# A change to a kernel

A Trainium2 kernel in Tile for eight cores. Each change is traced through the code before it is run; then its result is given, and at the end why.

## The inputs

From the reference program:

~~~python
kernel_name = 'mk_flamingo_gated_d1_seqx_r4_629428'
~~~

The reference program's inputs, by name, type and shape, before any split over the cores:

~~~text
x: bfloat16 [32, 256, 256]
ctx_2048: bfloat16 [32, 77, 512]
g_xattn: bfloat16 [1]
g_ffn: bfloat16 [1]
L0_xattn_w_qkv: bfloat16 [768, 256]
L0_xattn_w_proj: bfloat16 [256, 256]
L0_xattn_b_proj: bfloat16 [256]
L0_ffn_router_gate: bfloat16 [256, 8]
L0_ffn_gate_w: bfloat16 [8, 256, 1024]
L0_ffn_up_w: bfloat16 [8, 256, 1024]
L0_ffn_down_w: bfloat16 [8, 1024, 256]
~~~

## The kernel

This version passes the check below. Lines that stand in the diff are not repeated here, as marked.

~~~python
import concourse.bass as bass
import concourse.tile as tile
from concourse import mybir
BF = mybir.dt.bfloat16
F32 = mybir.dt.float32
I32 = mybir.dt.int32
U32 = mybir.dt.uint32
AF = mybir.ActivationFunctionType
ALU = mybir.AluOpType
AX = mybir.AxisListType
ALL = [list(range(8))]
MESH = ("core_a", "core_b", "hbm")
NB, NQ, NCX, NH = 4, 256, 77, 16
ROW = 129
CAP = 256
OOB = 1 << 20
def input_shard_spec():
    return {"x": (MESH, None, None), "ctx_2048": (MESH, None, None)}
def kernel(tc, ins, outs):
    nc = tc.nc
    x, ctx = ins["x"], ins["ctx_2048"]
    wqkv, wproj, bproj = ins["L0_xattn_w_qkv"], ins["L0_xattn_w_proj"], ins["L0_xattn_b_proj"]
    rgate, gw, uw, dw = ins["L0_ffn_router_gate"], ins["L0_ffn_gate_w"], ins["L0_ffn_up_w"], ins["L0_ffn_down_w"]
    out = outs[0]
    xd = [nc.dram_tensor(f"xd{h}", [8 * 512, ROW], I32) for h in range(2)]
    y2 = [nc.dram_tensor(f"y2{h}", [1024, 256], BF) for h in range(2)]
    from contextlib import ExitStack
# ... lines 28 to 51 stand in the diff
        for d in shape[1:]:
            n *= d
        t = t[:, 0:n]
# ... lines 55 to 60 stand in the diff
    cx = at.tile([128, NB, 512], BF, name="cx")
    gb = cs.tile([1, 2], BF, name="gb")
    bp = cs.tile([1, 256], BF, name="bp")
# ... lines 64 to 71 stand in the diff
    nc.scalar.dma_start(out=bp[:], in_=bproj[:].unsqueeze(0))
    nc.scalar.dma_start(out=rg[:], in_=rgate[:, :].rearrange("(k p) e -> p k e", p=128))
    NE = 6
    def load_expert(pool, e):
        g = pool.tile([128, 2, 1024], BF, name=f"wg{e}")
        u = pool.tile([128, 2, 1024], BF, name=f"wu{e}")
        d = pool.tile([128, 8, 256], BF, name=f"wd{e}")
        nc.sync.dma_start(out=g[:], in_=gw[e].rearrange("(k p) i -> p k i", p=128))
        nc.sync.dma_start(out=u[:], in_=uw[e].rearrange("(k p) i -> p k i", p=128))
        nc.sync.dma_start(out=d[:], in_=dw[e].rearrange("(k p) c -> p k c", p=128))
        return g, u, d
# ... lines 83 to 219 stand in the diff
                s = bigt()
                for gg in range(2):
                    for kt in range(2):
                        for jj in range(2):
# ... lines 224 to 234 stand in the diff
                h = 4 * g + j
                for kt in range(2):
                    c = ((g % 2) * 2 + kt) * 128
                    nc.tensor.matmul(o[:, h], lhsT=ps[:, j // 2, g // 2, j % 2, c:c + 128], rhs=vb[:, kt, h], start=kt == 0, stop=False)
                nc.tensor.matmul(o[:, h], lhsT=pc[0:NCX, j // 2, j % 2, g * 128:(g + 1) * 128], rhs=vb[0:NCX, 2, h], start=False, stop=True)
        rc = aw.tile([128, 16, 1], F32, name="rc")
        nc.vector.reciprocal(rc[:], o[:, :, 16:17])
        on = aw.tile([128, 16, 16], BF, name="on")
        nc.vector.tensor_tensor(on[:], o[:, :, 0:16], rc[:].to_broadcast([128, 16, 16]), ALU.mult)
        onf = on[:].rearrange("p h d -> p (h d)")
        pt = misc([128, 2, 128], BF)
        for k in range(2):
            nc.tensor.transpose(pt[:, k], onf[:, k * 128:(k + 1) * 128], ident[:])
        oT = aw.tile([128, 2, 128], BF, name="oT")
        nc.vector.tensor_copy(oT[:], pt[:])
        pp = misc([128, 256], F32)
        for k in range(2):
# ... lines 252 to 257 stand in the diff
        for o in done:
            tc.declare_no_dep(i, o, reason="distinct rows")
        done.append(i)
    def after(inst, done):
        for o in done:
# ... lines 263 to 318 stand in the diff
        z = wk.tile([128, 4, 1], F32, name="z")
        nc.vector.tensor_reduce(out=z[:, :, 0], in_=d[:], axis=AX.X, op=ALU.add)
        nc.vector.tensor_scalar(z[:], z[:], 1e-9, 1.0, ALU.mult, ALU.add)
        nc.vector.tensor_tensor(z[:], z[:], d[:, :, 1:2], ALU.add)
# ... lines 323 to 368 stand in the diff
            yt = wk.tile([128, 2, 256], BF, name="yt", bufs=4)
            ld = nc.sync.dma_start(out=yt[:], in_=y2[h][i * 256:(i + 1) * 256, :].rearrange("(k p) c -> p k c", p=128))
            after(ld, ydone[h])
            a = wk.tile([128, 256], F32, name="acc")
            nc.vector.scalar_tensor_tensor(out=a[:], in0=yt[:, 0], scalar=wts[h][:, i, 0:1], in1=x1[:, 2 * i + h], op0=ALU.mult, op1=ALU.add)
            nc.vector.scalar_tensor_tensor(out=fin[:, i], in0=yt[:, 1], scalar=wts[h][:, i, 1:2], in1=a[:], op0=ALU.mult, op1=ALU.add)
        with tc.collective(replica_groups=ALL, shared_outs=[every[h][:]], sems=1) as cc:
            (recv,) = cc.sems
            inc = cc.remote_dma_broadcast_einops(every[h][:].rearrange("p r i c -> p r (i c)"), fin[:].rearrange("p i c -> p (i c)"), remote_sem=recv, repeat="R p f -> S p R f")
# ... lines 378 to 395 stand in the diff
~~~

## The check

Each version is built for the chip and then run in the instruction-level simulator with its race detector on. The run must end, and the outputs must be finite and agree with the reference within bounds. A version can fail by a data race, a semaphore race, a deadlock, NaN or inf, wrong values, a read of memory that it has not written, or a refusal by the build. The simulator fills memory that was never written with NaN and refuses most reads of bytes that still belong to an earlier tile. Tile gives a tile its slot at its first write; tiles of one tag take their slots in the order in which the code first writes them, while other ready work may be reordered; a deadlock over slots is found when the kernel is built. The race detector takes semaphore waits and drains, with what follows from them, as order. Queue order serves between TensorE's matmuls and transposes, except in the row-tile case below; on another engine it does not order a compute instruction's write after an earlier compute instruction's read, whatever the distance. It also counts as data races, when nothing orders them, two engines on one PSUM bank and 32-partition quadrant, reads included; two matmuls from different row tiles of one tiling mode into one bank and quadrant; and two Pool instructions in which different Q7 cores both read or both write the same 16 partitions, the cores being counted from each operand's start partition. A wait on an engine's compute instruction covers its earlier compute instructions. Most reads of SBUF or PSUM bytes last written under another tensor's name are refused, padding included.

## Change 1, to the kernel above

~~~diff
--- before.py
+++ after.py
@@ -28,24 +28,22 @@
     es = ExitStack()
     cs = es.enter_context(tc.tile_pool(name="cs", bufs=1))
     wk = es.enter_context(tc.tile_pool(name="wk", bufs=2))
-    big = es.enter_context(tc.tile_pool(name="big", bufs=1, space=bass.MemoryType.PSUM))
-    msc = es.enter_context(tc.tile_pool(name="msc", bufs=1, space=bass.MemoryType.PSUM))
+    psm = es.enter_context(tc.tile_pool(name="psm", bufs=1, space=bass.MemoryType.PSUM))
     ats = ExitStack()
     at = ats.enter_context(tc.tile_pool(name="at", bufs=1))
     aw = ats.enter_context(tc.tile_pool(name="aw", bufs=2))
-    bigs = [big.tile([128, 2, 512], F32, name=f"bg{i}") for i in range(3)]
-    miscs = [msc.tile([128, 512], F32, name=f"ms{i}") for i in range(2)]
-    sgs = [cs.tile([128, 2, CAP], BF, name=f"sg{i}") for i in range(3)]
-    for t in miscs + sgs + bigs:
-        nc.vector.memset(t[:], 0.0)
-    turn = {"big": 0, "misc": 0, "sg": 0}
+    bigs = [psm.tile([128, 2, 512], F32, name=f"bg{i}") for i in range(2)]
+    ones_ = [psm.tile([128, 512], F32, name=f"ms{i}") for i in range(4)]
+    kinds = {"big": bigs, "sco": ones_[0:2], "misc": ones_[2:4], "gu": None}
+    turn = {k: 0 for k in kinds}
+    turn["sg"] = 0
     def take(kind, tiles):
         turn[kind] += 1
         return tiles[turn[kind] % len(tiles)]
     def bigt():
         return take("big", bigs)
-    def misc(shape, dt):
-        t = take("misc", miscs)[:]
+    def bank(kind, shape, dt):
+        t = take(kind, kinds[kind])[:]
         if dt != F32:
             t = t.bitcast(dt)
         n = 1
@@ -55,6 +53,10 @@
         if len(shape) == 3:
             t = t.rearrange("p (a b) -> p a b", a=shape[1])
         return t
+    def misc(shape, dt):
+        return bank("misc", shape, dt)
+    def sco(shape, dt):
+        return bank("sco", shape, dt)
     xb = cs.tile([128, 8, 256], BF, name="xb")
     wqn = at.tile([128, 6, 256], BF, name="wqn")
     wpn = at.tile([128, 2, 256], BF, name="wpn")
@@ -64,8 +66,8 @@
     rg = cs.tile([128, 2, 8], BF, name="rg")
     nc.sync.dma_start(out=xb[:, 0:2], in_=x[0:1].rearrange("b (q p) c -> p (b q) c", p=128))
     nc.scalar.dma_start(out=wqn[:], in_=wqkv[:, :].rearrange("(m p) c -> p m c", p=128))
-    nc.sync.dma_start(out=cx[0:NCX], in_=ctx[:, :, :].rearrange("b s d -> s b d"))
     nc.sync.dma_start(out=xb[:, 2:8], in_=x[1:4].rearrange("b (q p) c -> p (b q) c", p=128))
+    nc.scalar.dma_start(out=cx[0:NCX], in_=ctx[:, :, :].rearrange("b s d -> s b d"))
     nc.scalar.dma_start(out=gb[:, 0:1], in_=ins["g_xattn"][:].unsqueeze(0))
     nc.scalar.dma_start(out=gb[:, 1:2], in_=ins["g_ffn"][:].unsqueeze(0))
     nc.scalar.dma_start(out=wpn[:], in_=wproj[:, :].rearrange("(m p) c -> p m c", p=128))
@@ -83,137 +85,124 @@
     ident = cs.tile([128, 128], BF, name="ident")
     upper = cs.tile([128, 128], BF, name="upper")
     ones = cs.tile([128, 128], BF, name="ones")
+    mhalf = cs.tile([128, 8], F32, name="mhalf")
+    onef = cs.tile([1, 128], F32, name="onef")
+    wqT = at.tile([128, 2, 4, 4, 32], BF, name="wqT")
+    wkT = at.tile([128, 2, 4, 4, 32], BF, name="wkT")
+    nc.vector.memset(wqT[:], 0.0)
+    nc.vector.memset(wkT[:], 0.0)
+    nc.vector.memset(onef[:], 1.0)
     nc.gpsimd.memset(ones[:], 1.0)
     nc.gpsimd.affine_select(out=ident[:], in_=ones[:], compare_op=ALU.is_equal, fill=0.0, base=0, pattern=[[-1, 128]], channel_multiplier=1)
-    nc.gpsimd.affine_select(out=upper[:], in_=ones[:], compare_op=ALU.is_gt, fill=0.0, base=0, pattern=[[1, 128]], channel_multiplier=-1)
-    iota8 = cs.tile([128, 8], F32, name="iota8")
-    iota512 = cs.tile([128, 8], F32, name="iota512")
-    nc.gpsimd.iota(iota8[:], pattern=[[1, 8]], base=0, channel_multiplier=0, allow_small_or_imprecise_dtypes=True)
-    nc.gpsimd.iota(iota512[:], pattern=[[512, 8]], base=0, channel_multiplier=0, allow_small_or_imprecise_dtypes=True)
-    mhalf = cs.tile([128, 1], F32, name="mhalf")
     nc.gpsimd.memset(mhalf[:], -0.5)
-    blank = at.tile([128, 4, ROW], I32, name="blank")
-    nc.gpsimd.memset(blank[:], 0)
-    nc.gpsimd.memset(blank[:, :, 128:129], OOB)
-    for h in range(2):
-        for e in range(8):
-            nc.gpsimd.dma_start(out=xd[h][e * 512:(e + 1) * 512, :].rearrange("(c p) w -> p c w", p=128), in_=blank[:])
-    rows = [[[cs.tile([128, ROW], I32, name=f"row{h}{i}{k}") for k in range(2)] for i in range(4)] for h in range(2)]
-    for h in range(2):
-        for i in range(4):
-            for k in range(2):
-                nc.gpsimd.iota(rows[h][i][k][:, 128:129], pattern=[[0, 1]], base=i * 256 + k * 128, channel_multiplier=1)
-    W = [load_expert(cs, e) for e in range(NE)]
-    gt = cs.tile([1, 2], F32, name="gt")
-    nc.scalar.activation(gt[:], gb[:], AF.Tanh)
-    onef = cs.tile([1, 128], F32, name="onef")
-    nc.vector.memset(onef[:], 1.0)
-    tgp = misc([128, 2], F32)
-    nc.tensor.matmul(tgp[:], lhsT=onef[:], rhs=gt[:], start=True, stop=True)
-    tg = cs.tile([128, 2], F32, name="tg")
-    nc.vector.tensor_copy(tg[:], tgp[:])
-    wqT = at.tile([128, 2, 4, 4, 32], BF, name="wqT")
-    wkT = at.tile([128, 2, 4, 4, 32], BF, name="wkT")
-    wvT = at.tile([128, 2, 256], BF, name="wvT")
-    wpT = at.tile([128, 2, 256], BF, name="wpT")
-    nc.vector.memset(wqT[:], 0.0)
-    nc.vector.memset(wkT[:], 0.0)
-    for m in range(6):
-        pt = misc([128, 2, 128], BF)
-        for k in range(2):
-            nc.tensor.transpose(pt[:, k], wqn[:, m, k * 128:(k + 1) * 128], ident[:])
-        src = pt[:].rearrange("p k (g j d) -> p k g j d", g=2, j=4)
-        if m < 2:
-            for k in range(2):
-                nc.scalar.mul(wqT[:, k, 2 * m:2 * m + 2, :, 0:16], src[:, k], 0.25)
-        elif m < 4:
-            for k in range(2):
-                nc.vector.tensor_copy(wkT[:, k, 2 * (m - 2):2 * (m - 2) + 2, :, 0:16], src[:, k])
-        else:
-            nc.scalar.copy(wvT[:, :, (m - 4) * 128:(m - 3) * 128], pt[:])
-    for m in range(2):
-        pt = misc([128, 2, 128], BF)
-        for k in range(2):
-            nc.tensor.transpose(pt[:, k], wpn[:, m, k * 128:(k + 1) * 128], ident[:])
-        nc.scalar.copy(wpT[:, :, m * 128:(m + 1) * 128], pt[:])
+    cp = at.tile([128, NB, 16, 32], BF, name="cp")
+    nc.gpsimd.memset(cp[:], 0.0)
+    nc.gpsimd.memset(cp[:, :, :, 16:17], 1.0)
+    V = [at.tile([128, 3, 16, 17], BF, name=f"V{b}") for b in range(NB)]
+    for b in range(NB):
+        nc.gpsimd.memset(V[b][:, :, :, 16:17], 1.0)
+    NMP = 3
+    mpad = [at.tile([128, 4, 4, 32], BF, name=f"mpad{i}") for i in range(NMP)]
+    for i in range(NMP):
+        nc.gpsimd.memset(mpad[i][:], 0.0)
     oc = cs.tile([128, 1], F32, name="oc")
     nc.vector.tensor_reduce(out=oc[:], in_=ident[:].rearrange("p (j d) -> p j d", d=32)[:, :, 16], axis=AX.X, op=ALU.add)
     x1 = cs.tile([128, 8, 256], F32, name="x1")
-    mall = [cs.tile([128, 4, 2, 8], BF, name=f"mall{h}") for h in range(2)]
-    msum = [cs.tile([128, 4, 8], BF, name=f"msum{h}") for h in range(2)]
-    lgs = [cs.tile([128, 4, 8], F32, name=f"lg{h}") for h in range(2)]
-    mx8 = [cs.tile([128, 4, 8], F32, name=f"mx{h}") for h in range(2)]
-    def norm_scale(src):
-        st = wk.tile([128, 6], F32, name="st")
-        nc.vector.bn_stats(st[:], src)
-        mv = wk.tile([128, 2], F32, name="mv")
-        nc.vector.bn_aggr(mv[:], st[:])
-        nc.vector.tensor_scalar(mv[:, 1:2], mv[:, 1:2], 1e-5, None, ALU.add)
-        rs = wk.tile([128, 1], F32, name="rs")
-        nc.gpsimd.tensor_tensor(rs[:], mv[:, 1:2], mhalf[:], ALU.pow)
-        return mv, rs
     xnT = at.tile([128, 2, 1024], BF, name="xnT")
     qT = at.tile([128, 4, 1024], BF, name="qT")
     kT = [at.tile([128, 4, 336], BF, name=f"kT{b}") for b in range(NB)]
-    V = [at.tile([128, 3, 16, 17], BF, name=f"V{b}") for b in range(NB)]
-    mpad = [at.tile([128, 4, 4, 32], BF, name=f"mpad{i}") for i in range(2)]
-    for i in range(2):
-        nc.gpsimd.memset(mpad[i][:], 0.0)
-    for b in range(NB):
+    wvT = at.tile([128, 2, 256], BF, name="wvT")
+    wpT = at.tile([128, 2, 256], BF, name="wpT")
+    tg = cs.tile([128, 2], F32, name="tg")
+    def norm_scales(srcs, pool, name):
+        n = len(srcs)
+        st = pool.tile([128, n, 6], F32, name="st" + name, bufs=1)
+        mv = pool.tile([128, n, 2], F32, name="mv" + name, bufs=1)
+        for i, s in enumerate(srcs):
+            nc.vector.bn_stats(st[:, i], s)
+        for i in range(n):
+            nc.vector.bn_aggr(mv[:, i], st[:, i])
+        nc.vector.tensor_scalar(mv[:, :, 1:2], mv[:, :, 1:2], 1e-5, None, ALU.add)
+        nc.gpsimd.tensor_tensor(mv[:, :, 1], mv[:, :, 1], mhalf[:, 0:n], ALU.pow)
+        return mv
+    def weights(ms):
+        for m in ms:
+            pt = misc([128, 2, 128], BF)
+            for k in range(2):
+                nc.tensor.transpose(pt[:, k], wqn[:, m, k * 128:(k + 1) * 128], ident[:])
+            src = pt[:].rearrange("p k (g j d) -> p k g j d", g=2, j=4)
+            if m < 2:
+                for k in range(2):
+                    nc.scalar.mul(wqT[:, k, 2 * m:2 * m + 2, :, 0:16], src[:, k], 0.25)
+            elif m < 4:
+                for k in range(2):
+                    nc.vector.tensor_copy(wkT[:, k, 2 * (m - 2):2 * (m - 2) + 2, :, 0:16], src[:, k])
+            else:
+                nc.scalar.copy(wvT[:, :, (m - 4) * 128:(m - 3) * 128], pt[:])
+    def weights_proj():
+        for m in range(2):
+            pt = misc([128, 2, 128], BF)
+            for k in range(2):
+                nc.tensor.transpose(pt[:, k], wpn[:, m, k * 128:(k + 1) * 128], ident[:])
+            nc.scalar.copy(wpT[:, :, m * 128:(m + 1) * 128], pt[:])
+    def normed(b, mv, i0):
+        pt = misc([128, 2, 2, 128], BF) if False else bank("misc", [128, 512], BF).rearrange("p (k q n) -> p k q n", k=2, q=2)
         for qt in range(2):
             t = 2 * b + qt
-            mv, rs = norm_scale(xb[:, t])
             xn = aw.tile([128, 256], BF, name="xn")
-            nc.vector.tensor_scalar(xn[:], xb[:, t], mv[:, 0:1], rs[:], ALU.subtract, ALU.mult)
-            pt = misc([128, 2, 128], BF)
-            for k in range(2):
-                nc.tensor.transpose(pt[:, k], xn[:, k * 128:(k + 1) * 128], ident[:])
-            nc.scalar.copy(xnT[:, :, t * 128:(t + 1) * 128], pt[:])
+            nc.vector.tensor_scalar(xn[:], xb[:, t], mv[:, i0 + qt, 0:1], mv[:, i0 + qt, 1:2], ALU.subtract, ALU.mult)
+            for k in range(2):
+                nc.tensor.transpose(pt[:, k, qt], xn[:, k * 128:(k + 1) * 128], ident[:])
+        nc.scalar.copy(xnT[:, :, b * 256:(b + 1) * 256].rearrange("p k (q n) -> p k q n", q=2), pt)
+    def prep_ctx(b):
+        nc.vector.tensor_copy(cp[0:NCX, b, :, 0:16], cx[0:NCX, b, 0:256].rearrange("p (h d) -> p h d", d=16))
+        pt = misc([128, 4, 80], BF)
+        for g in range(4):
+            nc.tensor.transpose(pt[:, g, 0:NCX], cp[0:NCX, b, 4 * g:4 * g + 4].rearrange("p j d -> p (j d)"), ident[0:NCX, 0:NCX])
+        nc.vector.tensor_copy(kT[b][:, :, 256:256 + NCX], pt[:, :, 0:NCX])
+        nc.gpsimd.tensor_copy(V[b][0:NCX, 2, :, 0:16], cx[0:NCX, b, 256:512].rearrange("p (h d) -> p h d", d=16))
+    def prep_qk(b, w, isk):
         tk = slice(b * 256, (b + 1) * 256)
-        for w, isk in ((wqT, 0), (wkT, 1)):
-            p = bigt()
-            for g in range(4):
+        for a in range(2):
+            p = sco([128, 2, 256], F32)
+            for gg in range(2):
                 for k in range(2):
-                    nc.tensor.matmul(p[:, g // 2, (g % 2) * 256:(g % 2 + 1) * 256], lhsT=w[:, k, g].rearrange("p j d -> p (j d)"), rhs=xnT[:, k, tk], start=k == 0, stop=k == 1)
-            pv = p[:].rearrange("p a (g n) -> p (a g) n", g=2)
+                    nc.tensor.matmul(p[:, gg], lhsT=w[:, k, 2 * a + gg].rearrange("p j d -> p (j d)"), rhs=xnT[:, k, tk], start=k == 0, stop=k == 1)
             if isk:
-                nc.vector.tensor_scalar(kT[b][:, :, 0:256], pv, oc[:], None, ALU.add)
+                nc.vector.tensor_scalar(kT[b][:, 2 * a:2 * a + 2, 0:256], p[:], oc[:], None, ALU.add)
             else:
-                nc.scalar.copy(qT[:, :, tk], pv)
-        nc.gpsimd.memset(V[b][:], 1.0)
-        p = misc([128, 2, 256], F32)
+                nc.scalar.copy(qT[:, 2 * a:2 * a + 2, tk], p[:])
+    def prep_v(b):
+        p = sco([128, 2, 256], F32)
         for qt in range(2):
             for k in range(2):
                 nc.tensor.matmul(p[:, qt], lhsT=xnT[:, k, b * 256 + qt * 128:b * 256 + (qt + 1) * 128], rhs=wvT[:, k], start=k == 0, stop=k == 1)
         nc.scalar.copy(V[b][:, 0:2, :, 0:16], p[:].rearrange("p t (h d) -> p t h d", d=16))
-        nc.vector.tensor_copy(V[b][0:NCX, 2, :, 0:16], cx[0:NCX, b, 256:512].rearrange("p (h d) -> p h d", d=16))
-        cp = aw.tile([128, 16, 32], BF, name="cp")
-        nc.gpsimd.memset(cp[:], 0.0)
-        nc.gpsimd.memset(cp[:, :, 16:17], 1.0)
-        nc.vector.tensor_copy(cp[0:NCX, :, 0:16], cx[0:NCX, b, 0:256].rearrange("p (h d) -> p h d", d=16))
-        pt = misc([128, 4, 80], BF)
-        for g in range(4):
-            nc.tensor.transpose(pt[:, g, 0:NCX], cp[0:NCX, 4 * g:4 * g + 4].rearrange("p j d -> p (j d)"), ident[0:NCX, 0:NCX])
-        nc.vector.tensor_copy(kT[b][:, :, 256:256 + NCX], pt[:, :, 0:NCX])
-    def attend(b, qt, u):
+    qas, pss, pcs = {}, {}, {}
+    def s1(b, qt, u):
         t = 2 * b + qt
         tok = slice(t * 128, (t + 1) * 128)
-        mp = mpad[u % 2]
-        kb, vb = kT[b], V[b]
+        mp = mpad[u % NMP]
+        kb = kT[b]
         for jp in range(2):
-            s = bigt()
+            ss = [sco([128, 4, NCX], F32) for _ in range(2)]
             for g in range(4):
                 for jj in range(2):
                     r = slice(32 * (2 * jp + jj), 32 * (2 * jp + jj) + 32)
-                    nc.tensor.matmul(s[:, jj, g * NCX:(g + 1) * NCX], lhsT=qT[r, g, tok], rhs=kb[r, g, 256:256 + NCX], start=True, stop=True)
-            nc.vector.tensor_reduce(out=mp[:, :, 2 * jp:2 * jp + 2, 16].rearrange("p g j -> p j g"), in_=s[:, :, 0:4 * NCX].rearrange("p j (g n) -> p j g n", g=4), axis=AX.X, op=ALU.max, negate=True)
+                    nc.tensor.matmul(ss[jj][:, g], lhsT=qT[r, g, tok], rhs=kb[r, g, 256:256 + NCX], start=True, stop=True)
+            for jj in range(2):
+                nc.vector.tensor_reduce(out=mp[:, :, 2 * jp + jj, 16], in_=ss[jj], axis=AX.X, op=ALU.max, negate=True)
         mt = misc([128, 4, 128], F32)
         for g in range(4):
             nc.tensor.matmul(mt[:, g], lhsT=mp[:, g].rearrange("p j d -> p (j d)"), rhs=ident[:], start=True, stop=True)
-        qa = aw.tile([128, 4, 128], BF, name="qa")
+        qa = aw.tile([128, 4, 128], BF, name="qa", bufs=3)
         nc.vector.tensor_tensor(qa[:], mt[:], qT[:, :, tok], ALU.add)
+        qas[u] = qa
+    def s2(b, qt, u):
+        kb, qa = kT[b], qas[u]
         ps = aw.tile([128, 2, 2, 2, 512], BF, name="ps")
         pc = aw.tile([128, 2, 2, 512], BF, name="pc")
+        pss[u], pcs[u] = ps, pc
         for jp in range(2):
             rr = [slice(32 * (2 * jp + jj), 32 * (2 * jp + jj) + 32) for jj in range(2)]
             for gp in range(2):
@@ -224,11 +213,16 @@
                             c = (gg * 2 + kt) * 128
                             nc.tensor.matmul(s[:, jj, c:c + 128], lhsT=kb[rr[jj], 2 * gp + gg, kt * 128:(kt + 1) * 128], rhs=qa[rr[jj], 2 * gp + gg, :], start=True, stop=True)
                 nc.scalar.activation(ps[:, jp, gp], s[:], AF.Exp)
+                yield
             s = bigt()
             for g in range(4):
                 for jj in range(2):
                     nc.tensor.matmul(s[0:NCX, jj, g * 128:(g + 1) * 128], lhsT=kb[rr[jj], g, 256:256 + NCX], rhs=qa[rr[jj], g, :], start=True, stop=True)
             nc.scalar.activation(pc[0:NCX, jp], s[0:NCX], AF.Exp)
+            yield
+    def s3(b, qt, u):
+        t = 2 * b + qt
+        vb, ps, pc = V[b], pss[u], pcs[u]
         o = misc([128, 16, 17], F32)
         for g in range(4):
             for j in range(4):
@@ -252,6 +246,43 @@
             nc.tensor.matmul(pp[:], lhsT=oT[:, k], rhs=wpT[:, k], start=k == 0, stop=False)
         nc.tensor.matmul(pp[:], lhsT=ones[0:1, :], rhs=bp[:], start=False, stop=True)
         nc.vector.scalar_tensor_tensor(out=x1[:, t], in0=pp[:], scalar=tg[:, 0:1], in1=xb[:, t], op0=ALU.mult, op1=ALU.add)
+    mv0 = norm_scales([xb[:, 0], xb[:, 1]], aw, "a")
+    weights([0, 1, 2, 3])
+    normed(0, mv0, 0)
+    prep_qk(0, wqT, 0)
+    prep_ctx(0)
+    prep_qk(0, wkT, 1)
+    mv1 = norm_scales([xb[:, t] for t in range(2, 8)], aw, "b")
+    weights([4, 5])
+    prep_v(0)
+    nc.gpsimd.affine_select(out=upper[:], in_=ones[:], compare_op=ALU.is_gt, fill=0.0, base=0, pattern=[[1, 128]], channel_multiplier=-1)
+    iota8 = cs.tile([128, 8], F32, name="iota8")
+    iota512 = cs.tile([128, 8], F32, name="iota512")
+    nc.gpsimd.iota(iota8[:], pattern=[[1, 8]], base=0, channel_multiplier=0, allow_small_or_imprecise_dtypes=True)
+    nc.gpsimd.iota(iota512[:], pattern=[[512, 8]], base=0, channel_multiplier=0, allow_small_or_imprecise_dtypes=True)
+    blank = at.tile([128, 2, ROW], I32, name="blank")
+    nc.gpsimd.memset(blank[:], 0)
+    nc.gpsimd.memset(blank[:, :, 128:129], OOB)
+    for h in range(2):
+        for e in range(8):
+            nc.sync.dma_start(out=xd[h][e * 512:e * 512 + 256, :].rearrange("(c p) w -> p c w", p=128), in_=blank[:])
+    rows = [cs.tile([128, 4, 2, ROW], I32, name=f"row{h}") for h in range(2)]
+    for h in range(2):
+        nc.gpsimd.iota(rows[h][:, :, :, 128], pattern=[[256, 4], [128, 2]], base=0, channel_multiplier=1)
+    sgs = [cs.tile([128, 2, CAP], BF, name=f"sg{i}") for i in range(3)]
+    for t in sgs:
+        nc.gpsimd.memset(t[:], 0.0)
+    W = [load_expert(cs, e) for e in range(NE)]
+    gt = cs.tile([1, 2], F32, name="gt")
+    nc.scalar.activation(gt[:], gb[:], AF.Tanh)
+    tgp = misc([128, 2], F32)
+    nc.tensor.matmul(tgp[:], lhsT=onef[:], rhs=gt[:], start=True, stop=True)
+    nc.vector.tensor_copy(tg[:], tgp[:])
+    weights_proj()
+    mall = [cs.tile([128, 4, 2, 8], BF, name=f"mall{h}") for h in range(2)]
+    msum = [cs.tile([128, 4, 8], BF, name=f"msum{h}") for h in range(2)]
+    lgs = [cs.tile([128, 4, 8], F32, name=f"lg{h}") for h in range(2)]
+    mx8 = [cs.tile([128, 4, 8], F32, name=f"mx{h}") for h in range(2)]
     SYNC = mybir.DependencyInfo(mybir.DependencyClass.Sync, mybir.DependencyReason.DATA)
     def scatter(done, dst, idx, src, **kw):
         i = nc.gpsimd.indirect_dma_start(out=dst[:, :], out_offset=bass.IndirectOffsetOnAxis(ap=idx, axis=0), in_=src, in_offset=None, **kw).ins
@@ -263,56 +294,60 @@
             tc.add_manual_dep(inst.ins, o.name, SYNC, reason="scattered rows")
     xdone = [[], []]
     ydone = [[], []]
-    def route(b, h):
-        t = 2 * b + h
-        mv, rs = norm_scale(x1[:, t])
-        r0 = rows[h][b][0][:, 0:128].bitcast(BF)
-        r1 = rows[h][b][1][:, 0:128].bitcast(BF)
-        nc.vector.tensor_scalar(r0, x1[:, t], mv[:, 0:1], rs[:], ALU.subtract, ALU.mult)
-        nc.vector.tensor_copy(r1, r0)
-        pt = misc([128, 2, 128], BF)
-        for k in range(2):
-            nc.tensor.transpose(pt[:, k], r0[:, k * 128:(k + 1) * 128], ident[:])
-        xT = wk.tile([128, 2, 128], BF, name="xT")
+    def route(h):
+        mv = norm_scales([x1[:, 2 * b + h] for b in range(4)], wk, "r")
+        pt = misc([128, 2, 512], BF)
+        for b in range(4):
+            r0 = rows[h][:, b, 0, 0:128].bitcast(BF)
+            r1 = rows[h][:, b, 1, 0:128].bitcast(BF)
+            nc.vector.tensor_scalar(r0, x1[:, 2 * b + h], mv[:, b, 0:1], mv[:, b, 1:2], ALU.subtract, ALU.mult)
+            nc.vector.tensor_copy(r1, r0)
+            for k in range(2):
+                nc.tensor.transpose(pt[:, k, b * 128:(b + 1) * 128], r0[:, k * 128:(k + 1) * 128], ident[:])
+        xT = wk.tile([128, 2, 512], BF, name="xT", bufs=1)
         nc.vector.tensor_copy(xT[:], pt[:])
-        lp = misc([128, 8], F32)
-        for k in range(2):
-            nc.tensor.matmul(lp[:], lhsT=xT[:, k], rhs=rg[:, k], start=k == 0, stop=k == 1)
-        lg = lgs[h][:, b]
-        nc.vector.tensor_copy(lg, lp[:])
-        ix = wk.tile([128, 8], U32, name="ix")
-        nc.vector.max(mx8[h][:, b], lg)
-        nc.vector.max_index(ix[:], mx8[h][:, b], lg)
-        ixf = wk.tile([128, 2], F32, name="ixf")
-        nc.vector.tensor_copy(ixf[:], ix[:, 0:2])
-        for k in range(2):
-            nc.vector.tensor_scalar(mall[h][:, b, k], iota8[:], ixf[:, k:k + 1], None, ALU.is_equal)
-        nc.vector.tensor_tensor(msum[h][:, b], mall[h][:, b, 0], mall[h][:, b, 1], ALU.add)
-        pos = misc([128, 8], F32)
-        nc.tensor.matmul(pos[:], lhsT=upper[:], rhs=msum[h][:, b], start=True, stop=b == 0)
-        for i in range(b):
-            nc.tensor.matmul(pos[:], lhsT=ones[:], rhs=msum[h][:, i], start=False, stop=i == b - 1)
-        pb = wk.tile([128, 1, 8], F32, name="pb")
-        nc.vector.tensor_tensor(pb[:, 0], pos[:], iota512[:], ALU.add)
-        sl = wk.tile([128, 2, 8], F32, name="sl")
-        nc.vector.tensor_tensor(sl[:], mall[h][:, b], pb[:].to_broadcast([128, 2, 8]), ALU.mult)
-        of = wk.tile([128, 2], F32, name="of")
-        nc.vector.tensor_reduce(out=of[:], in_=sl[:], axis=AX.X, op=ALU.add)
-        oi = wk.tile([128, 2], U32, name="oi")
+        lp = misc([128, 4, 8], F32)
+        for b in range(4):
+            for k in range(2):
+                nc.tensor.matmul(lp[:, b], lhsT=xT[:, k, b * 128:(b + 1) * 128], rhs=rg[:, k], start=k == 0, stop=k == 1)
+        lg = lgs[h]
+        nc.vector.tensor_copy(lg[:], lp[:])
+        ix = wk.tile([128, 4, 8], U32, name="ix")
+        for b in range(4):
+            nc.vector.max(mx8[h][:, b], lg[:, b])
+        for b in range(4):
+            nc.vector.max_index(ix[:, b], mx8[h][:, b], lg[:, b])
+        ixf = wk.tile([128, 4, 2, 1], F32, name="ixf")
+        nc.vector.tensor_copy(ixf[:, :, :, 0], ix[:, :, 0:2])
+        i8 = iota8[:].rearrange("p (a b e) -> p a b e", a=1, b=1).to_broadcast([128, 4, 2, 8])
+        nc.vector.tensor_tensor(mall[h][:], ixf[:].to_broadcast([128, 4, 2, 8]), i8, ALU.is_equal)
+        nc.vector.tensor_tensor(msum[h][:], mall[h][:, :, 0], mall[h][:, :, 1], ALU.add)
+        pos = misc([128, 5, 8], F32)
+        for b in range(5):
+            if b < 4:
+                nc.tensor.matmul(pos[:, b], lhsT=upper[:], rhs=msum[h][:, b], start=True, stop=b == 0)
+            for i in range(b):
+                nc.tensor.matmul(pos[:, b], lhsT=ones[:], rhs=msum[h][:, i], start=b == 4 and i == 0, stop=i == b - 1)
+        pb = wk.tile([128, 4, 1, 8], F32, name="pb")
+        i512 = iota512[:].rearrange("p (a e) -> p a e", a=1).to_broadcast([128, 4, 8])
+        nc.vector.tensor_tensor(pb[:, :, 0], pos[:, 0:4], i512, ALU.add)
+        cf = wk.tile([1, 16], F32, name="cf")
+        nc.vector.tensor_scalar(cf[:, 0:8], pos[0:1, 4], 8.0, float(CAP), ALU.max, ALU.min)
+        nc.vector.tensor_scalar(cf[:, 8:16], pos[0:1, 4], 128.0, 252.0, ALU.is_gt, ALU.mult)
+        sl = wk.tile([128, 4, 2, 8], F32, name="sl")
+        nc.vector.tensor_tensor(sl[:], mall[h][:], pb[:].to_broadcast([128, 4, 2, 8]), ALU.mult)
+        of = wk.tile([128, 8], F32, name="of")
+        nc.vector.tensor_reduce(out=of[:].rearrange("p (a b) -> p a b", a=4), in_=sl[:], axis=AX.X, op=ALU.add)
+        oi = wk.tile([128, 8], U32, name="oi")
         nc.vector.tensor_copy(oi[:], of[:])
-        for k in range(2):
-            scatter(xdone[h], xd[h], oi[:, k:k + 1], rows[h][b][k][:])
-    cnti = [cs.tile([1, 24], I32, name=f"cnti{h}") for h in range(2)]
+        nc.vector.tensor_scalar(cf[:, 8:16], cf[:, 8:16], 4.0, None, ALU.add)
+        nc.vector.tensor_copy(cnti[h][:, 0:16], cf[:, 0:16])
+        for b in range(4):
+            for k in range(2):
+                scatter(xdone[h], xd[h], oi[:, 2 * b + k:2 * b + k + 1], rows[h][:, b, k])
+    cnti = [cs.tile([1, 16], I32, name=f"cnti{h}") for h in range(2)]
     wts = [cs.tile([128, 4, 2], F32, name=f"wts{h}") for h in range(2)]
     def gates(h):
-        cp = misc([128, 8], F32)
-        for i in range(4):
-            nc.tensor.matmul(cp[:], lhsT=ones[:], rhs=msum[h][:, i], start=i == 0, stop=i == 3)
-        cf = wk.tile([1, 24], F32, name="cf")
-        nc.vector.tensor_scalar(cf[:, 0:8], cp[0:1], 8.0, float(CAP), ALU.max, ALU.min)
-        nc.vector.tensor_scalar(cf[:, 8:16], cp[0:1], 128.0, 252.0, ALU.is_gt, ALU.mult)
-        nc.vector.tensor_scalar(cf[:, 8:16], cf[:, 8:16], 4.0, None, ALU.add)
-        nc.vector.tensor_copy(cnti[h][:, 0:16], cf[:, 0:16])
         d = wk.tile([128, 4, 8], F32, name="d")
         nc.vector.tensor_tensor(d[:], mx8[h][:], mx8[h][:, :, 0:1].to_broadcast([128, 4, 8]), ALU.subtract)
         nc.scalar.activation(d[:], d[:], AF.Exp)
@@ -323,46 +358,97 @@
         nc.vector.reciprocal(z[:], z[:])
         nc.vector.tensor_scalar(z[:], z[:], tg[:, 1:2], None, ALU.mult)
         nc.vector.tensor_tensor(wts[h][:], d[:, :, 0:2], z[:].to_broadcast([128, 4, 2]), ALU.mult)
-    def experts(h):
+    units = [(b, h) for h in range(2) for b in range(NB)]
+    s1(0, 0, 0)
+    for u in range(10):
+        if u < 3:
+            b = u + 1
+            normed(b, mv1, 2 * (b - 1))
+            prep_ctx(b)
+            prep_qk(b, wqT, 0)
+            prep_qk(b, wkT, 1)
+            prep_v(b)
+        if u + 1 < 8:
+            s1(*units[u + 1], u + 1)
+        if u < 8:
+            for _ in s2(*units[u], u):
+                pass
+        if 1 <= u <= 8:
+            s3(*units[u - 1], u - 1)
+        if u == 4 or u == 8:
+            route(u // 4 - 1)
+            gates(u // 4 - 1)
+    ats.close()
+    ev = es.enter_context(tc.tile_pool(name="ev", bufs=1))
+    every = [ev.tile([128, 8, 4, 256], BF, name=f"every{h}") for h in range(2)]
+    W += [load_expert(ev, e) for e in range(NE, 8)]
+    gup = [(bigs[0][:, 0], bigs[0][:, 1]), (bigs[1][:, 0], bigs[1][:, 1]), (ones_[0][:], ones_[1][:])]
+    turn["gu"] = 0
+    seen = set()
+    items = [(h, e) for h in range(2) for e in range(8)]
+    reg = {}
+    def counts(h):
         _, npe = nc.values_load_multi_w_load_instructions(cnti[h][0:1, 0:16], engines=[mybir.EngineType.PE], min_val=4, max_val=CAP)
         _, nact = nc.values_load_multi_w_load_instructions(cnti[h][0:1, 0:8], engines=[mybir.EngineType.Activation], min_val=4, max_val=CAP)
-        for e in range(8):
-            r0, r1 = nc.tensor.shape_register((e % 4) * 2), nc.tensor.shape_register((e % 4) * 2 + 1)
-            ra = nc.scalar.shape_register(e % 4)
-            nc.tensor.move_shape([r0, r1], [[(1, npe[e])], [(1, npe[8 + e])]])
-            nc.scalar.move_shape([ra], [[(1, nact[e]), (CAP, 2)]])
-            xr = wk.tile([128, 2, ROW], I32, name="xr", bufs=4)
-            ld = nc.sync.dma_start(out=xr[:], in_=xd[h][e * 512:e * 512 + CAP, :].rearrange("(c p) w -> p c w", p=128))
-            after(ld, xdone[h])
-            pt = misc([128, 2, CAP], BF)
-            for c in range(2):
-                xrb = xr[:, c, 0:128].bitcast(BF)
+        reg[h] = npe, nact
+    xrs, xTs, hTs, regs = {}, {}, {}, {}
+    def fetch(i):
+        h, e = items[i]
+        xr = wk.tile([128, 2, ROW], I32, name="xr", bufs=5)
+        ld = nc.sync.dma_start(out=xr[:], in_=xd[h][e * 512:e * 512 + CAP, :].rearrange("(c p) w -> p c w", p=128))
+        after(ld, xdone[h])
+        xrs[i] = xr
+    def turned(i):
+        pt = ones_[2][:].bitcast(BF)[:, 0:512].rearrange("p (k n) -> p k n", k=2)
+        for c in range(2):
+            xrb = xrs[i][:, c, 0:128].bitcast(BF)
+            for k in range(2):
+                nc.tensor.transpose(pt[:, k, c * 128:(c + 1) * 128], xrb[:, k * 128:(k + 1) * 128], ident[:])
+        xT = wk.tile([128, 2, CAP], BF, name="xeT", bufs=3)
+        nc.scalar.copy(xT[:], pt)
+        xTs[i] = xT
+    def gate_up(i, ip):
+        h, e = items[i]
+        if ip == 0:
+            npe, nact = reg[h]
+            r = nc.tensor.shape_register((e % 4) * 2), nc.tensor.shape_register((e % 4) * 2 + 1), nc.scalar.shape_register(e % 4)
+            nc.tensor.move_shape([r[0], r[1]], [[(1, npe[e])], [(1, npe[8 + e])]])
+            nc.scalar.move_shape([r[2]], [[(1, nact[e]), (CAP, 2)]])
+            regs[i] = r
+            hTs[i] = wk.tile([128, 8, CAP], BF, name="hT")
+        r0, r1, ra = regs[i]
+        turn["gu"] += 1
+        q = turn["gu"] % 3
+        first = ("gu", q) not in seen
+        seen.add(("gu", q))
+        xT, hT = xTs[i], hTs[i]
+        for s in range(2):
+            p = gup[q][s]
+            w = W[e][s]
+            for ii in range(2):
+                ic = 2 * ip + ii
                 for k in range(2):
-                    nc.tensor.transpose(pt[:, k, c * 128:(c + 1) * 128], xrb[:, k * 128:(k + 1) * 128], ident[:])
-            xT = wk.tile([128, 2, CAP], BF, name="xeT", bufs=3)
-            nc.scalar.copy(xT[:], pt[:])
-            hT = wk.tile([128, 8, CAP], BF, name="hT")
-            for ip in range(4):
-                p = bigt()
-                for w, s in ((W[e][0], 0), (W[e][1], 1)):
-                    for ii in range(2):
-                        ic = 2 * ip + ii
-                        for k in range(2):
-                            nc.tensor.matmul(p[:, s, ii * CAP:(ii + 1) * CAP].shape_from_register(r0), lhsT=w[:, k, ic * 128:(ic + 1) * 128], rhs=xT[:, k].shape_from_register(r0), start=k == 0, stop=k == 1)
-                sg = take("sg", sgs)
-                nc.scalar.activation(sg[:].shape_from_register(ra), p[:, 0].rearrange("p (a n) -> p a n", a=2).shape_from_register(ra), AF.Silu)
-                nc.vector.tensor_tensor(hT[:, 2 * ip:2 * ip + 2], sg[:], p[:, 1].rearrange("p (a n) -> p a n", a=2), ALU.mult)
-            yp = misc([128, 2, 256], F32)
-            for c in range(2):
-                for ic in range(8):
-                    o, r = yp[:, c], W[e][2][:, ic]
-                    if c:
-                        o, r = o.shape_from_register(r1), r.shape_from_register(r1)
-                    nc.tensor.matmul(o, lhsT=hT[:, ic, c * 128:(c + 1) * 128], rhs=r, start=ic == 0, stop=ic == 7)
-            ys = wk.tile([128, 2, 256], BF, name="ys", bufs=3)
-            nc.vector.tensor_copy(ys[:], yp[:])
-            for c in range(2):
-                scatter(ydone[h], y2[h], xr[:, c, 128:129].bitcast(U32), ys[:, c], bounds_check=1023, oob_is_err=False)
+                    o, xx = p[:, ii * CAP:(ii + 1) * CAP], xT[:, k]
+                    if not first:
+                        o, xx = o.shape_from_register(r0), xx.shape_from_register(r0)
+                    nc.tensor.matmul(o, lhsT=w[:, k, ic * 128:(ic + 1) * 128], rhs=xx, start=k == 0, stop=k == 1)
+        sg = take("sg", sgs)
+        nc.scalar.activation(sg[:].shape_from_register(ra), gup[q][0].rearrange("p (a n) -> p a n", a=2).shape_from_register(ra), AF.Silu)
+        nc.vector.tensor_tensor(hT[:, 2 * ip:2 * ip + 2], sg[:], gup[q][1].rearrange("p (a n) -> p a n", a=2), ALU.mult)
+    def down(i):
+        h, e = items[i]
+        r1, hT = regs[i][1], hTs[i]
+        yp = ones_[3][:].rearrange("p (c n) -> p c n", c=2)
+        for c in range(2):
+            for ic in range(8):
+                o, r = yp[:, c], W[e][2][:, ic]
+                if c and i:
+                    o, r = o.shape_from_register(r1), r.shape_from_register(r1)
+                nc.tensor.matmul(o, lhsT=hT[:, ic, c * 128:(c + 1) * 128], rhs=r, start=ic == 0, stop=ic == 7)
+        ys = wk.tile([128, 2, 256], BF, name="ys", bufs=3)
+        nc.scalar.copy(ys[:], yp)
+        for c in range(2):
+            scatter(ydone[h], y2[h], xrs[i][:, c, 128:129].bitcast(U32), ys[:, c], bounds_check=1023, oob_is_err=False)
     def combine(h):
         fin = wk.tile([128, 4, 256], BF, name="fin")
         for i in range(4):
@@ -378,18 +464,23 @@
             cc.wait_inc(recv, inc, acquire=[every[h][:]])
         for r in range(8):
             nc.sync.dma_start(out=out[4 * r:4 * r + 4, h * 128:(h + 1) * 128, :].rearrange("b p c -> p b c"), in_=every[h][:, r])
-    u = 0
-    for h in range(2):
-        for b in range(NB):
-            attend(b, h, u)
-            route(b, h)
-            u += 1
-        gates(h)
-    ats.close()
-    ev = es.enter_context(tc.tile_pool(name="ev", bufs=1))
-    every = [ev.tile([128, 8, 4, 256], BF, name=f"every{h}") for h in range(2)]
-    W += [load_expert(ev, e) for e in range(NE, 8)]
-    for h in range(2):
-        experts(h)
-        combine(h)
+    counts(0)
+    for i in range(4):
+        fetch(i)
+    turned(0)
+    for i in range(16):
+        if i == 8:
+            counts(1)
+        for ip in range(4):
+            gate_up(i, ip)
+            if ip == 1 and i:
+                down(i - 1)
+            if ip == 1 and i + 4 < 16:
+                fetch(i + 4)
+            if ip == 2 and i + 1 < 16:
+                turned(i + 1)
+        if i == 8:
+            combine(0)
+    down(15)
+    combine(1)
     es.close()
~~~

### Trace

1. Hunks in order.
   - Pools: `big`+`msc` become `psm`, with `bigs` of 2 tiles × 2 banks and `ones_` of 4 banks. The PSUM memsets go.
   - `sco` and `misc` each rotate over two banks. `cx` moves to the scalar queue.
   - Setup: `cp` becomes one `at` tile for all batches, and there are three `mpad`. `V` gets only column 16 preset, and norms are batched under `st…`/`mv…`.
   - Attention splits into `s1`, `s2`, `s3`, and `qa` has `bufs=3`.
   - Late setup: `blank` halves, `rows` is one tile per half, and `sgs` are cleared on Pool.
   - `route` is batched over four `b`, with `pos[:, 4]` as the total. `cnti` is 16 wide.
   - Experts become `fetch`, `turned`, `gate_up` and `down`, with `gup` over six banks and `xr` `bufs=5`. The tail is a new loop.

2. PSUM space: `bigs` 2×2 plus `ones_` 4×1 gives 8 banks. The Trainium skill's PSUM page gives 8 banks per partition, so this fits exactly.

3. Does a removed memset leave unwritten bytes to be read? `s2` fills `s[:, jj, c:c + 128]` for c = 0, 128, 256, 384, so all 512 columns are written. The context tile is read at `s[0:NCX]`, the same 77 rows written. `s1` reads `ss[jj]` at 4×77, all written. In `gate_up`, q runs 1, 2, 0. Each first visit has `first` true and writes 256+256 full columns; the fourth visit (q=1) writes `r0` columns and leaves older finite values. `down(0)` writes both halves in full because of `if c and i`. Later trips leave finite stale columns whose rows carry `OOB` and are dropped by `bounds_check=1023`. The three `sgs` are zeroed before a partial Silu. Nothing unwritten is met.

4. Row tiles in one bank? `s1` puts jj=0 in one `sco` bank and jj=1 in the other. For jp=1 the same banks come back with rows 64 and 96, but each bank's `tensor_reduce` lies between, a read that the next write must wait for. In `s2`, `s[:, jj, …]` gives each jj its own bank of the pair, and the Exp stands before reuse.

5. Accumulation in `pos`: for b=0, `upper` has start and stop. For b=2, `upper` starts, then `ones` for i=0, 1, stopping at i=1. For b=4 there is no `upper`; `start=b == 4 and i == 0` starts it and i=3 stops it. Groups run one after another, so clearing the bank's bits harms no open group. `pos[0:1, 4]` is the total, equal to the former `cp` sum.

6. Indices: `rows` iota gives 256·b+128·k+p, the old `base=i * 256 + k * 128` plus p. `oi[:, 2 * b + k]` matches `of` viewed as (a b). `blank` covers e·512 to e·512+255, exactly what `fetch` reads.

7. Could slots deadlock? `ps` has two: `s2(u)` needs that of u−2, whose `s3` came a trip earlier. `qa` has three, two live. `xr` has five: `fetch(i + 4)` takes the slot of i−1 just after `down(i - 1)`. `hT` has two: i takes that of i−2, already finished by `down`. At i=15 no fetch remains and `down(15)` follows. `mpad[u % 3]` is an explicit reuse with tracked reads. `combine(0)` at i=8 comes after `down(7)`, issued inside that trip at ip=1. No cycle shows.

8. Operand legality: Pool touches only SBUF in `tensor_copy(V[b]…)`, the `pow` and the memsets. VectorE takes one PSUM input in `qa`, `pb` and `hT`. The `V` bytes read are columns 0:16 from `prep_v` or the context copy, and 16 from the preset.

9. SBUF: does growth in `cp`, `mpad`, `qa`, `xr` and `xT` fit? `cs`, `wk`, `at` and `aw` are all open during attention. In bytes per partition, each tile rounded up to 32:
   - `cs`: xb 4096, gb 32, bp 512, rg 32, W 6·12288 = 73728, ident/upper/ones 768, mhalf 32, onef 512, oc 32, x1 8192, tg 32, iotas 64, rows 2·4128 = 8256, sgs 3072, gt 32, mall 256, msum 128, lgs 256, mx8 256, cnti 128, wts 64. Sum 100480.
   - `wk`: str 96, mvr 32, xT 2048, ix 256, ixf 64, pb 256, cf 128, sl 512, of 64, oi 64, d 256, z 64, xr 5·1056 = 5280, xeT 3072, hT 8192, ys 3072, fin 4096, yt 4096, acc 2048. Sum 33696.
   - `at`: cx 4096, wqn 3072, wpn 1024, wqT 2048, wkT 2048, cp 4096, V 6528, mpad 3072, xnT 4096, qT 8192, kT 10752, wvT 1024, wpT 1024, blank 1056. Sum 52128.
   - `aw`: norms 320, xn 1024, qa 3072, ps 16384, pc 8192, rc 128, on 1024, oT 1024. Sum 31168.
   - Total 217472.

10. The Trainium skill's SBUF page gives 224 KiB less 16 KiB of descriptor scratch, about 208 KiB, or 212992 bytes. The new total is 4480 above. Cross-check on the passing version:
    - `cs` 100992, with sixteen `rows` tiles of 544 and `cnti` of 96.
    - `wk` 30912, with xr 4·1056 and xT 1024.
    - `at` 48032, without cp, with two mpad and blank 2080.
    - `aw` 31872, with cp 2048 and qa 2048.
    - Total 211808, which is 1184 under the limit, so count and limit agree with a pass there.
    - The change adds −512 + 2784 + 4096 − 704 = 5664. Rounding cannot account for 4480.

11. Could the phases save it? `xr`, `hT`, `fin` and `yt` are first written after `ats.close()`. They belong to `wk`, which was opened before `at` and stays open to the end, and a pool's slots are `bufs` per tag. If the pool holds its whole area from opening, `at` and `aw` cannot borrow those bytes. The printed lines do not show the allocator, so some doubt stays.

12. Weighing: banks, groups, slots, indices and written bytes all close. The one count that does not close is SBUF, about 4.4 KiB too much while `aw` is open, and it would be met while building, ahead of any run. The forecast is a refusal by the build for lack of space.

Verdict before the run: the build refuses it (chance of passing: 27 in 100).

### Result

The version was refused by the build.

~~~text
ValueError: Not enough space for pool "aw" with 30.4375 kb per partition, max_allocated=0 in MemoryType.SB. There was 25.90625 kb per partition left
Pool allocated at kernel.py:42
~~~

## Trying a fix

Steps 9 and 10 found this fault: 30.4375 kb is the 31168 bytes of `aw`, and 25.90625 kb left makes it 4640 bytes short. `hT` holds 8192 bytes of `wk` but is first used after `ats.close()`; moving it to `ev` covers the shortage.

~~~diff
--- before.py
+++ after.py
@@ -416,5 +416,5 @@
             nc.scalar.move_shape([r[2]], [[(1, nact[e]), (CAP, 2)]])
             regs[i] = r
-            hTs[i] = wk.tile([128, 8, CAP], BF, name="hT")
+            hTs[i] = ev.tile([128, 8, CAP], BF, name="hT", bufs=2)
         r0, r1, ra = regs[i]
         turn["gu"] += 1
~~~

Removing `hT` from `wk` leaves 34720 bytes for the 31168 of `aw`, 3552 to spare. `ev` grows from 57344 to 65536 bytes, below the 83296 that `at` and `aw` release. `hT` keeps two slots; it now waits for the attention tiles of `at` and `aw`, all used earlier in the code, and every byte read is written first. The larger risk is a fault in the rewritten phases that the build refusal hid. Chance of passing: 77 in 100.

The patched version passed the check.

The run confirms that the 8192 bytes of `hT` in `wk` were enough to free, and that the refusal hid no second fault that the check reports; the patched version was not run on a chip. The patch cures the fault and keeps every part of the change. Moving `xr`, likewise first written after `ats.close()`, would free 5280 bytes.

## Why change 1 failed

A pool must fit whole beside the pools still open, by the message; the Trainium skill's SBUF page gives about 208 KiB usable per partition. A tag counts in its pool from the pool's opening, even when it is first written after `ats.close()`. Before the change the four pools came to 211872 bytes, 960 under the 212832 that the message implies. The change adds 5600 net, which leaves them 4640 over.

On a chip. The build refuses this version, so no program exists and nothing reaches a chip.

The trace in hindsight. Steps 9 to 11 decided it, and step 9 recounts exactly.

- Step 10, "`wk` 30912": the tags give 30976. Hence "Total 211808" is 211872, "1184 under the limit" is 1120, "2784" is 2720 and "5664" is 5600.
- Step 10, "4480 above": the message puts the ceiling at 212832, 160 below the 212992 used. The printed code does not show what holds those 160 bytes. Step 12's "about 4.4 KiB" repeats the slip: the true shortage is about 4.5 KiB.

Step 11 left open whether tags of `wk` written later could share space with `at` and `aw`. The result settles that they could not while they stood in `wk`, and the passing run shows that `hT` fits once its pool opens after those two close. The run brought out no second fault.

To carry over. When a change adds buffers or widens tiles in pools open together, add the padded bytes of every tag, times its `bufs`, in those pools against the usable SBUF, counting in an early-opened pool also the tags first written only after a later pool closes.
